# Batched softmax reciprocals, clamp folded into the Pool rounding, earlier third row tile of the second attention product, and reordered SP, DVE and Pool schedules

A Trainium2 kernel in raw Bass, reviewed for correctness before it was run.

## The reference

~~~python
import numpy as np
import jax
import jax.numpy as jnp
def _softmax(x, axis=-1):
    return jax.nn.softmax(x, axis=axis)
def _gelu(x):
    return jax.nn.gelu(x, approximate=True)
def _silu(x):
    return jax.nn.silu(x)
def _sigmoid(x):
    return jax.nn.sigmoid(x)
def _layernorm(x, axis=-1, eps=1e-05):
    m = jnp.mean(x, axis=axis, keepdims=True)
    v = jnp.var(x, axis=axis, keepdims=True)
    return (x - m) / jnp.sqrt(v + eps)
def _scatter_add(tgt, idx, src, axis=0):
    return tgt.at[idx].add(src)
def _segment_sum(src, seg, n):
    return jax.ops.segment_sum(src, seg, n)
kernel_name = 'mk_conv_attn_hybrid_d2_conv_nchw512_r2_f0da52'
def setup_inputs(seed: int=0):
    np.random.seed(seed)
    _w = jnp.asarray
    def _rec_inputs():
        import jax
        import jax.numpy as jnp
        _gk = jax.random.key(seed)
        x = 7.22e-05 + 1 * jax.random.normal(jax.random.fold_in(_gk, 1), (16, 256, 32, 32), jnp.float32)
        return x
    x = _rec_inputs()
    def _L0_conv_setup():
        import jax, jax.numpy as jnp
        import numpy as np
        GROUPS = 8
        EPS = 1e-05
        def group_norm(x, w, b, groups=GROUPS, eps=EPS):
            B, C, H, W = x.shape
            xg = x.reshape(B, groups, C // groups, H, W)
            mean = xg.mean(axis=(2, 3, 4), keepdims=True)
            var = xg.var(axis=(2, 3, 4), keepdims=True)
            xg = (xg - mean) * jax.lax.rsqrt(var + eps)
            x = xg.reshape(B, C, H, W)
            return x * w[None, :, None, None] + b[None, :, None, None]
        key = jax.random.key(seed)
        ks = jax.random.split(key, 7)
        C = 256
        x = jax.random.normal(ks[0], (16, C, 32, 32), dtype=jnp.float32)
        norm_w = jnp.ones((C,), dtype=jnp.float32)
        norm_b = jnp.zeros((C,), dtype=jnp.float32)
        s = 1.0 / np.sqrt(C)
        qkv_w = jax.random.uniform(ks[1], (3 * C, C), jnp.float32, -s, s)
        qkv_b = jax.random.uniform(ks[2], (3 * C,), jnp.float32, -s, s)
        proj_w = jax.random.uniform(ks[3], (C, C), jnp.float32, -s, s)
        proj_b = jax.random.uniform(ks[4], (C,), jnp.float32, -s, s)
        return {'x': x, 'norm_w': norm_w, 'norm_b': norm_b, 'qkv_w': qkv_w, 'qkv_b': qkv_b, 'proj_w': proj_w, 'proj_b': proj_b}
    _L0_conv_all = _L0_conv_setup()
    _L0_conv_in = {k: v for k, v in _L0_conv_all.items() if k in ('norm_w', 'norm_b', 'qkv_w', 'qkv_b', 'proj_w', 'proj_b')}
    del _L0_conv_all
    def _L1_attn_setup():
        import jax, jax.numpy as jnp
        import numpy as np
        EPS = 1e-12
        key = jax.random.key(seed)
        x = jax.random.normal(key, (8, 1024, 256), dtype=jnp.float32)
        return {'x': x}
    _L1_attn_all = _L1_attn_setup()
    _L1_attn_in = {k: v for k, v in _L1_attn_all.items() if k in ()}
    del _L1_attn_all
    def _L1_ffn_setup():
        import jax, jax.numpy as jnp
        import numpy as np
        IN_FEATURES = 256
        FEATURES = 256
        BATCH, SEQ = (8, 4096)
        def _ste(x_orig, y_proc):
            return x_orig + jax.lax.stop_gradient(y_proc - x_orig)
        key = jax.random.key(seed)
        kx, kw = jax.random.split(key)
        x = jax.random.normal(kx, (BATCH, SEQ, IN_FEATURES), dtype=jnp.float32)
        weight = jax.random.normal(kw, (IN_FEATURES, FEATURES), dtype=jnp.float32) / np.sqrt(IN_FEATURES)
        bias = jnp.zeros((FEATURES,), dtype=jnp.float32)
        return {'x': x, 'weight': weight, 'bias': bias}
    _L1_ffn_all = _L1_ffn_setup()
    _L1_ffn_in = {k: v for k, v in _L1_ffn_all.items() if k in ('weight', 'bias')}
    del _L1_ffn_all
    return {'x': x, 'L0_conv_norm_w': _L0_conv_in['norm_w'], 'L0_conv_norm_b': _L0_conv_in['norm_b'], 'L0_conv_qkv_w': _L0_conv_in['qkv_w'], 'L0_conv_qkv_b': _L0_conv_in['qkv_b'], 'L0_conv_proj_w': _L0_conv_in['proj_w'], 'L0_conv_proj_b': _L0_conv_in['proj_b'], 'L1_ffn_weight': _L1_ffn_in['weight'], 'L1_ffn_bias': _L1_ffn_in['bias']}
def reference(x, L0_conv_norm_w, L0_conv_norm_b, L0_conv_qkv_w, L0_conv_qkv_b, L0_conv_proj_w, L0_conv_proj_b, L1_ffn_weight, L1_ffn_bias):
    import jax
    import jax.numpy as jnp
    def _L0_conv_ref(x, norm_w, norm_b, qkv_w, qkv_b, proj_w, proj_b):
        import jax, jax.numpy as jnp
        import numpy as np
        GROUPS = 8
        EPS = 1e-05
        def group_norm(x, w, b, groups=GROUPS, eps=EPS):
            B, C, H, W = x.shape
            xg = x.reshape(B, groups, C // groups, H, W)
            mean = xg.mean(axis=(2, 3, 4), keepdims=True)
            var = xg.var(axis=(2, 3, 4), keepdims=True)
            xg = (xg - mean) * jax.lax.rsqrt(var + eps)
            x = xg.reshape(B, C, H, W)
            return x * w[None, :, None, None] + b[None, :, None, None]
        B, C, H, W = x.shape
        h_in = x
        xn = group_norm(x, norm_w, norm_b)
        qkv = jnp.einsum('oc,bchw->bohw', qkv_w, xn) + qkv_b[None, :, None, None]
        q, k, v = jnp.split(qkv, 3, axis=1)
        q = q.reshape(B, C, H * W)
        k = k.reshape(B, C, H * W)
        v = v.reshape(B, C, H * W)
        attn = jnp.einsum('bci,bcj->bij', q, k) / jnp.sqrt(jnp.asarray(C, x.dtype))
        attn = jax.nn.softmax(attn, axis=-1)
        out = jnp.einsum('bij,bcj->bci', attn, v).reshape(B, C, H, W)
        out = jnp.einsum('oc,bchw->bohw', proj_w, out) + proj_b[None, :, None, None]
        return h_in + out
    def _L1_attn_ref(x):
        import jax, jax.numpy as jnp
        import numpy as np
        EPS = 1e-12
        xn = x / (jnp.linalg.norm(x, axis=-1, keepdims=True) + EPS)
        scores = jnp.einsum('bid,bjd->bij', xn, xn)
        scores = scores * scores
        weights = jax.nn.softmax(scores, axis=-1)
        context = jnp.einsum('bij,bjd->bid', weights, x)
        return context
    def _L1_ffn_ref(x, weight, bias):
        import jax, jax.numpy as jnp
        import numpy as np
        IN_FEATURES = 256
        FEATURES = 256
        BATCH, SEQ = (8, 4096)
        def _ste(x_orig, y_proc):
            return x_orig + jax.lax.stop_gradient(y_proc - x_orig)
        weight_centered = weight - jnp.mean(weight)
        weight_bin = jnp.sign(weight_centered)
        weight_bin_ste = _ste(weight, weight_bin)
        scale_gamma = jnp.mean(jnp.abs(weight))
        effective_weight = weight_bin_ste * scale_gamma
        y = jnp.dot(x, effective_weight) + bias
        act_clipped = jnp.clip(y, -1.0, 1.0)
        quant_dequant = jnp.round(act_clipped * 7.0) / 7.0
        return _ste(y, quant_dequant)
    def _gn(v, G=32, eps=1e-05):
        B_, C_, H_, W_ = v.shape
        g = v.reshape(B_, G, C_ // G, H_, W_)
        m = jnp.mean(g, axis=(2, 3, 4), keepdims=True)
        s = jnp.var(g, axis=(2, 3, 4), keepdims=True)
        return ((g - m) / jnp.sqrt(s + eps)).reshape(v.shape)
    def _ln_c(v, eps=1e-06):
        m = jnp.mean(v, axis=1, keepdims=True)
        s = jnp.var(v, axis=1, keepdims=True)
        return (v - m) / jnp.sqrt(s + eps)
    def _ln_t(v, eps=1e-05):
        m = jnp.mean(v, axis=-1, keepdims=True)
        s = jnp.var(v, axis=-1, keepdims=True)
        return (v - m) / jnp.sqrt(s + eps)
    def _to_tokens(v):
        B_, C_, H_, W_ = v.shape
        return v.reshape(B_, C_, H_ * W_).transpose(0, 2, 1)
    def _from_tokens(t, like):
        B_, C_, H_, W_ = like.shape
        return t.transpose(0, 2, 1).reshape(B_, C_, H_, W_)
    x = _L0_conv_ref(x, L0_conv_norm_w, L0_conv_norm_b, L0_conv_qkv_w, L0_conv_qkv_b, L0_conv_proj_w, L0_conv_proj_b)
    t = _to_tokens(x)
    t = t + _L1_attn_ref(_ln_t(t))
    t = t + _L1_ffn_ref(_ln_t(t), L1_ffn_weight, L1_ffn_bias)
    x = _from_tokens(t, x)
    return x
_drawn_inputs = setup_inputs
def setup_inputs(seed=0):
    import zlib
    import numpy as np
    out = dict(_drawn_inputs(seed))
    spreads = {'L0_conv_norm_w': (1.0, 0.6), 'L0_conv_norm_b': (0.0, 0.1), 'L1_ffn_bias': (0.0, 0.1)}
    factors = {}
    for name, (base, spread) in spreads.items():
        noise = np.random.default_rng([zlib.crc32(name.encode()), seed]).standard_normal(out[name].shape)
        drawn = base * np.exp(spread * noise) if base else spread * noise
        out[name] = jnp.asarray(drawn.astype(out[name].dtype))
    for name, factor in factors.items():
        out[name] = (out[name] * factor).astype(out[name].dtype)
    return out
~~~

## The kernel before

This version passed the check below.

Parts that the change does not touch are left out, as marked.

~~~python
import math
from contextlib import ExitStack
import concourse.bass as bass
from concourse import mybir
F32 = mybir.dt.float32
F32R = mybir.dt.float32r
ALU = mybir.AluOpType
ACT = mybir.ActivationFunctionType
AX = mybir.AxisListType
P = 128
BANK = 512
Q = 32
GROUPS = 8
GN_EPS = 1e-5
LN_EPS = 1e-5
NORM_EPS = 1e-12
LEVELS = 7.0
ROUND = 1.5 * 2.0 ** 23
def build(nc, x, norm_w, norm_b, qkv_w, qkv_b, proj_w, proj_b, ffn_w, ffn_b, out):
    B, C, H, W = x.shape
    N = H * W
    KC = C // P
    NT = N // P
    HALF = N // 2
    HT = NT // 2
    ROOT_C = math.sqrt(C)
    DEEP = 4
    PARTS = [(J, 0, (J + 1) * P) for J in range(NT - 1)] + [(NT - 1, 0, HALF), (NT - 1, HALF, N)]
    NP = len(PARTS)
    SQ = P // Q
# ... lines 31 to 33 left out
    SENT = NT - 1
    SENT_OF = [(SENT + 1) // 2, SENT // 2]
    GROUP_OF = [g for g, (n0, n1) in enumerate(GROUPS1) for _ in range(n0, n1)]
# ... lines 37 to 44 left out
    with ExitStack() as ctx:
        def sb(name, shape, dt=F32):
            return ctx.enter_context(nc.sbuf_tensor(name, shape, dt))
        def ps(name, shape):
            return ctx.enter_context(nc.psum_tensor(name, shape, F32))
        def sem(name):
            return ctx.enter_context(nc.semaphore(name))
# ... lines 52 to 98 left out
        e_scratch = nc.dram_tensor("e_scratch", (NT, P, N), F32).ap()
        e2_scratch = nc.dram_tensor("e2_scratch", (len(E2G), P, (NT - 1) * P), F32).ap()
        ln2_scratch = nc.dram_tensor("ln2_scratch", (2, P, N), F32).ap()
        ln2_in = ln2_scratch.rearrange("h (q c) (b f) -> h b c q f", q=SQ, b=SQ)
        ln2_back = [expo[:, 2], expo[:, 3]]
        tok_scratch = nc.dram_tensor("tok_scratch", (2, P, N), F32).ap()
# ... lines 105 to 184 left out
        v_up = sem("v_up")
        v_hi_made = sem("v_hi_made")
        v_made = sem("v_made")
        s1_up = sem("s1_up")
        max_made = sem("max_made")
        e1_made = sem("e1_made")
        e1_turned = sem("e1_turned")
        e1_written = [sem("e1_written0"), sem("e1_written1")]
        e1_landed = [sem("e1_landed0"), sem("e1_landed1")]
        eT_hi_made = sem("eT_hi_made")
        eT_made = [sem("eT_made0"), sem("eT_made1")]
        eT_last_up = sem("eT_last_up")
        eT_last_hi_made = sem("eT_last_hi_made")
        eT_last_made = sem("eT_last_made")
        pv1_up = sem("pv1_up")
        t1_steps = sem("t1_steps")
        t1_made = sem("t1_made")
        ln1_stats_made = sem("ln1_stats_made")
        ln1_mv_made = sem("ln1_mv_made")
        ln1_pool = sem("ln1_pool")
        ln1_scale = sem("ln1_scale")
        ln1_made = sem("ln1_made")
        val_hi_made = sem("val_hi_made")
        val_made = sem("val_made")
        len_steps = sem("len_steps")
        cos_made = sem("cos_made")
        cosT_up = sem("cosT_up")
        cosT_hi_made = sem("cosT_hi_made")
        cosT_made = sem("cosT_made")
        s2_up = sem("s2_up")
        sq2_made = sem("sq2_made")
        e2_made = sem("e2_made")
        p_hi_made = sem("p_hi_made")
        p_made = sem("p_made")
        p_last_made = sem("p_last_made")
        e2_turned = sem("e2_turned")
        e2_written = [sem("e2_written0"), sem("e2_written1")]
# ... lines 222 to 225 left out
        t2_steps = sem("t2_steps")
        t2_made = sem("t2_made")
        ln2_stats_made = sem("ln2_stats_made")
        ln2_mv_made = sem("ln2_mv_made")
        ln2_pool = sem("ln2_pool")
        ln2_scale = sem("ln2_scale")
        ln2_made = sem("ln2_made")
        ln2_turned = sem("ln2_turned")
        ln2_written = [sem("ln2_written0"), sem("ln2_written1")]
        ln2_landed = [sem("ln2_landed0"), sem("ln2_landed1")]
        ln2T_up = sem("ln2T_up")
        ln2T_hi_made = sem("ln2T_hi_made")
        ln2T_made = sem("ln2T_made")
        y_up = sem("y_up")
        y_made = sem("y_made")
        clip_made = sem("clip_made")
        q_steps = sem("q_steps")
        q_made = sem("q_made")
        tT_up = sem("tT_up")
        out_made = sem("out_made")
        tok_turned = sem("tok_turned")
        tok_written = [sem("tok_written0"), sem("tok_written1")]
        tok_landed = [sem("tok_landed0"), sem("tok_landed1")]
        last_steps = sem("last_steps")
        last_out = sem("last_out")
        stored = [sem("stored0"), sem("stored1")]
        NORM_LOADS, FFN_LOADS = 16 * 2, 16 * 3
        block = ctx.enter_context(nc.Block())
        y_turn = [turn[:, m * HALF:(m + 1) * HALF] for m in range(KC)]
        y_wide = [wide[0][:, m * HALF:(m + 1) * HALF] for m in range(KC)]
        PLACES = dict(y=[y_turn, y_turn], tT=[turn, turn])
        LAST = dict(ln2T=[wide[1], turn], y=[y_wide, [narrow[0][:, :], narrow[1][:, :]]], tT=[wide[1], wide[0]])
        def tile(t):
            return slice(t * P, (t + 1) * P)
        def by_tile(a):
            return a.rearrange("p (n q t) -> p q n t", q=SQ, t=Q)
# ... lines 262 to 279 left out
        def _(sp):
# ... lines 281 to 283 left out
            def store(f, hf):
                sp.wait_ge(out_made, 2 * f + hf + 1)
                for k in range(KC):
                    sp.dma_start(out_quad_d[f, k, :, :, hf * P:(hf + 1) * P],
                                 y_sb[:, hf, k].rearrange("p (q f) -> p q f", q=SQ)).then_inc(stored[hf], 16)
            def store_last(hf, k):
                sp.wait_ge(last_out, KC * hf + k + 1)
                sp.dma_start(out_quad_d[B - 1, k, :, :, hf * P:(hf + 1) * P],
                             y_sb[:, hf, k].rearrange("p (q f) -> p q f", q=SQ)).then_inc(stored[hf], 16)
            def load_quads(b):
                for q in range(SQ):
# ... lines 295 to 313 left out
            def send(b, n):
                sp.wait_ge(e1_turned, SENT * b + n + 1)
                sp.dma_start(e_scratch[n], e_turned[:, n % 2]).then_inc(e1_written[n % 2], 16)
            def fetch(b, n):
                due = 16 * (SENT_OF[n % 2] * b + n // 2 + 1)
                sp.wait_ge(e1_written[n % 2], due)
# ... lines 320 to 353 left out
            def second(b, f):
# ... lines 355 to 357 left out
                fetch2(b, 0)
                if f is not None:
                    store(f, 1)
                send2(b, 1)
                send2(b, 2)
                fetch2(b, 1)
                send2(b, 3)
                fetch2(b, 2)
                send2(b, 4)
                fetch2(b, 3)
                fetch2(b, 4)
            def front(b, f):
                if f is not None:
                    for hf in range(2):
                        send_ln2(f, hf)
                        fetch_ln2(f, hf)
                for n in range(SENT - 2):
                    send(b, n)
                    if n < SENT - 3:
                        fetch(b, n)
                send(b, SENT - 2)
                fetch(b, SENT - 3)
                send(b, SENT - 1)
                fetch(b, SENT - 2)
                fetch(b, SENT - 1)
                if f is not None:
                    for hf in range(2):
                        send_tok(f, hf)
                    for hf in range(2):
                        fetch_tok(f, hf)
            reload(1)
            front(0, None)
            reload_quads(1)
            second(0, None)
            with sp.Fori(1, B - 1) as b:
                reload(b + 1)
                front(b, b - 1)
                reload_quads(b + 1)
                second(b, b - 1)
            front(B - 1, B - 2)
            second(B - 1, B - 2)
            for hf in range(2):
                for k in range(KC):
                    store_last(hf, k)
# ... lines 402 to 404 left out
        def _(pe):
# ... lines 406 to 476 left out
            def scores1(b, n):
                if n == 0:
                    pe.wait_ge(a_made, 2 * b + 2)
                if n >= 2:
                    pe.wait_ge(e1_made, NT * b + n - 1)
                halves = [slice(0, BANK), slice(BANK, N)]
                parts = []
# ... lines 484 to 487 left out
                three(parts, [wide[n % 2][:, s] for s in halves]).then_inc(s1_up, 1)
            def product(o, block_parts, value_hi, value_lo):
                w = value_hi(0).shape[-1]
                for j in range(NT):
# ... lines 492 to 496 left out
            def product1(b, n):
# ... lines 498 to 501 left out
                elif n == 3:
                    pe.wait_ge(e1_made, NT * b + 7)
                elif n == 4:
                    pe.wait_ge(e1_made, NT * b + 8)
                elif n in (5, 6, 7):
                    pe.wait_ge(t1_made, NT * b + n - 2)
# ... lines 508 to 514 left out
            def turn_last_e1(b):
                pe.wait_ge(e1_made, NT * b + NT)
                for j in range(NT):
                    mm = pe.transpose(turn[:, tile(j)], expo[:, (NT - 1) % DEEP, tile(j)], ident[:, :])
                mm.then_inc(eT_last_up, 1)
            def turn_cos(b, g):
                n0, n1 = GROUPS1[g]
                w = (n1 - n0) * P
                if g:
                    pe.wait_ge(cosT_made, N1 * b + g)
                else:
                    pe.wait_ge(t1_made, NT * b + 2)
# ... lines 527 to 532 left out
            def scores2(b, u):
                J, c0, c1 = PARTS[u]
                pe.wait_ge(cosT_made, N1 * b + GROUP_OF[J] + 1)
                if J < 2:
                    pe.wait_ge(e1_made, NT * b + NT - 1 + J)
                else:
                    pe.wait_ge(sq2_made, NP * b + J - 1)
# ... lines 540 to 549 left out
                three(parts, [wide[J % 2][:, o + s.start:o + s.stop] for s in cuts]).then_inc(s2_up, 1)
            def product2_block(b, n, j, first, last):
                if j < n:
                    g = E2G_OF[n]
                    pe.wait_ge(e2T_made[e2_slot(g)], 16 * (e2_count(b, g) + 1))
                hi, lo = prob[:, 0, j, tile(n)], prob[:, 1, j, tile(n)]
                w = C + 2
                o = out2[n % 4]
                pe.matmul(o[:, 0:w], hi, val[:, j, 0:w], start=j == first, stop=False)
                pe.matmul(o[:, 0:C], hi, val[:, j, w:w + C], start=False, stop=False, skip_group_check=True)
                mm = pe.matmul(o[:, 0:w], lo, val[:, j, 0:w], start=False, stop=j == last)
                if j == last:
                    mm.then_inc(pv2_up, 1)
            def products2_begin(b):
                pe.wait_ge(t1_made, NT * b + 6)
                pe.wait_ge(val_made, N1 * b + 1)
                pe.wait_ge(p_made, (NT - 1) * b + 2)
                product2_block(b, 0, 0, 0, 7)
                product2_block(b, 0, 1, 0, 7)
                product2_block(b, 1, 1, 1, 7)
            def products2_end(b):
                pe.wait_ge(val_made, N1 * b + N1)
                for j in range(2, NT):
                    if j == NT - 2:
                        product2_block(b, 1, 0, 1, 7)
                    if j < NT - 1:
                        pe.wait_ge(p_made, (NT - 1) * b + j + 1)
                    else:
                        pe.wait_ge(p_last_made, 2 * b + 1)
                    for n in (0, 1):
                        product2_block(b, n, j, n, 7)
            def product2(b, n):
                if n >= 4:
                    pe.wait_ge(t2_made, NT * b + n - 3)
                elif n == 3:
                    pe.wait_ge(cosT_made, N1 * b + N1)
                if n == HT:
                    pe.wait_ge(p_last_made, 2 * b + 2)
                for j in range(NT):
                    product2_block(b, n, j, 0, 7)
            def turn_ln2(f, hf, places):
                for t in range(HT):
                    pe.wait_ge(ln2_made, NT * f + HT * hf + t + 1)
                    for k in range(KC):
                        mm = pe.transpose(places["ln2T"][hf][:, k * HALF + t * P:k * HALF + (t + 1) * P],
                                          ln2[:, HT * hf + t, tile(k)], ident[:, :])
                mm.then_inc(ln2T_up, 1)
            def ffn(f, hf):
# ... lines 598 to 621 left out
            def front(b, f, more):
# ... lines 623 to 645 left out
                if f is not None:
                    pe.wait_ge(y_made, 4 * f + 2)
                    ffn(f, 1)
                scores1(b, 4)
# ... lines 650 to 661 left out
                if f is not None:
                    pe.wait_ge(y_made, 4 * f + 4)
                turn_last_e1(b)
                product1(b, 4)
# ... lines 666 to 668 left out
                product1(b, 6)
                turn_cos(b, 1)
                product1(b, 7)
                scores2(b, 2)
                turn_cos(b, 2)
                scores2(b, 3)
                products2_begin(b)
                scores2(b, 4)
                turn_cos(b, 3)
                scores2(b, 5)
                scores2(b, 6)
                scores2(b, 7)
                scores2(b, 8)
            def back(b):
                products2_end(b)
                for n in range(2, NT):
                    product2(b, n)
            pe.wait_ge(consts_made, 3)
            group_means(0)
            group_vars(0)
            for k in range(KC):
                query_weights(k)
            prepare()
            pe.wait_ge(prep_dve, 3)
            front(0, None, True)
            with pe.Fori(1, B - 1) as b:
                back(b - 1)
                front(b, b - 1, True)
            back(B - 2)
            front(B - 1, B - 2, False)
            f = B - 1
            products2_end(f)
            for n in range(2, NT - 1):
                product2(f, n)
            pe.wait_ge(sq2_made, NP * f + NP)
            turn_ln2(f, 0, LAST)
            product2(f, NT - 1)
            ffn_last(f, 0, LAST)
            turn_ln2(f, 1, LAST)
            turn_t(f, 0, LAST)
            pe.wait_ge(y_made, 4 * f + KC)
            turn_t(f, 1, LAST)
            ffn_last(f, 1, LAST)
        @block.scalar
        def _(act):
            def normalise(b, k, again):
                act.wait_ge(gn_scale, b + 1)
                if again:
# ... lines 717 to 733 left out
            def exp1(b, n):
                act.wait_ge(max_made, NT * b + n + 1)
                if n >= DEEP:
                    act.wait_ge(e1_turned, SENT * b + n - DEEP + 1)
                act.activation(expo[:, n % DEEP], wide[n % 2][:, :], ACT.Exp, bias=neg_max[:, n:n + 1],
                               accum_out=row_sum1[:, n:n + 1]).then_inc(e1_made, 1)
            def e1T_hi(b, n):
                act.wait_ge(e1_landed[n % 2], 16 * SQ * (SENT_OF[n % 2] * b + n // 2 + 1))
# ... lines 742 to 749 left out
            def layer_norm1(b, g):
                n0, n1 = GROUPS1[g]
                act.wait_ge(ln1_scale, N1 * b + g + 1)
                if g >= 2:
                    act.wait_ge(val_made, N1 * b + min(g - 1, 2))
                for n in range(n0, n1):
                    act.activation(ln_x[:, n % DEEP], tok[:, n], ACT.Identity, bias=ln_shift[:, n:n + 1],
# ... lines 757 to 762 left out
            def unit_rows(b, g):
                n0, n1 = GROUPS1[g]
                act.wait_ge(len_steps, 3 * (N1 * b + g + 1))
                act.wait_ge(ln1_made, NT * b + n1)
                if g >= 2:
                    act.wait_ge(cosT_up, N1 * b + min(g - 1, 2))
                for n in range(n0, n1):
                    act.activation(cos_x[:, n % DEEP], ln_x[:, n % DEEP], ACT.Copy, scale=len_i[:, n:n + 1]
# ... lines 771 to 775 left out
            def cosT_hi(b, g):
                n0, n1 = GROUPS1[g]
                w = (n1 - n0) * P
                act.wait_ge(cosT_up, N1 * b + g + 1)
                act.activation(tokT_hi[:, :, n0 * P:n1 * P], narrow[1][:, 0:KC * w].rearrange("p (k t) -> p k t", k=KC),
                               ACT.Copy).then_inc(cosT_hi_made, 1)
            def square2(b, u):
# ... lines 783 to 786 left out
                elif J < DEEP:
                    act.wait_ge(e1_turned, SENT * b + DEEP + J + 1)
                if J >= DEEP:
                    act.wait_ge(p_made, (NT - 1) * b + J - DEEP + 1)
# ... lines 791 to 818 left out
            def ffn_out(f, hf, reuse):
# ... lines 820 to 822 left out
                for m in range(KC):
                    act.activation(by_quad(y_sb[:, hf, m]), by_tile(PLACES["y"][hf][m]), ACT.Identity,
                                   bias=ffn_b_c[:, m:m + 1], scale=w_mean[:, 1:2]).then_inc(y_made, 1)
            def ffn_out_last(f, hf, places):
                act.wait_ge(stored[hf], 16 * KC * f)
                for m in range(KC):
                    act.wait_ge(y_up, 2 * f + KC * hf + m + 1)
                    act.activation(by_quad(y_sb[:, hf, m]), by_tile(places["y"][hf][m]), ACT.Identity,
                                   bias=ffn_b_c[:, m:m + 1], scale=w_mean[:, 1:2]).then_inc(y_made, 1)
            def front(b, f, more, reuse=True):
                if f is not None:
# ... lines 834 to 946 left out
        def _(dve):
            def aside(semaphore, value):
                dve.wait_ge(semaphore, value)
                dve.memset(carrier[:, :], 0.0)
# ... lines 951 to 953 left out
            def prepare():
# ... lines 955 to 958 left out
                g = wide[0][:, 0:KC * C].rearrange("p (k c) -> p k c", k=KC)
                dve.tensor_scalar(qk_hi[:, :, :], g, scale, None, ALU.mult).then_inc(prep_dve, 1)
                dve.wait_ge(prep_dve, 2)
                dve.scalar_tensor_tensor(qk_lo[:, :, :], g, scale, qk_hi[:, :, :].bitcast(F32),
                                         ALU.mult, ALU.subtract).then_inc(prep_dve, 1)
                dve.wait_ge(qkv_b_loaded, 16)
                for o in range(KC):
# ... lines 966 to 969 left out
                dve.wait_ge(prep_pe, 3)
                dve.tensor_scalar(a_bias[:, :], narrow[1][:, 0:KC], scale, None, ALU.mult).then_inc(prep_dve, 1)
                first_norm_lo(1)
                dve.wait_ge(prep_pe, 4)
# ... lines 974 to 979 left out
                dve.tensor_tensor(out_bias[:, :], narrow[0][:, 0:C], out_bias[:, :], ALU.add
                                  ).then_inc(prep_dve, 1)
                dve.tensor_reduce(w_sum[:, 0:1], ffn_ld, AX.XY, ALU.add).then_inc(prep_dve, 1)
            def weight_means():
                dve.wait_ge(prep_pe, 6)
# ... lines 985 to 1007 left out
            def gn_variance(b):
                dve.wait_ge(gn_var_up, b + 1)
                dve.tensor_scalar(gn_v[:, :], gn_up, GN_EPS, None, ALU.add).then_inc(gn_var, 1)
            def x_tokens(b, g):
                dve.wait_ge(quad_biased, 2 * b + g + 1)
# ... lines 1013 to 1015 left out
            def query_lo(b, m):
                dve.wait_ge(a_hi_made, 2 * b + m + 1)
                dve.scalar_tensor_tensor(a_lo[:, m], wide[m][:, :], a_bias[:, m:m + 1], a_hi[:, m].bitcast(F32),
                                         ALU.add, ALU.subtract).then_inc(a_made, 1)
            def value_lo(b, p):
                dve.wait_ge(v_hi_made, 4 * b + p + 1)
                dve.tensor_sub(v[:, 2 * p:2 * p + 2, C:2 * C], narrow[p % 2][:, :].rearrange("p (t c) -> p t c", t=2),
                               v[:, 2 * p:2 * p + 2, 0:C].bitcast(F32)).then_inc(v_made, 1)
            def row_max(b, n):
                dve.wait_ge(s1_up, NT * b + n + 1)
                dve.tensor_reduce(neg_max[:, n:n + 1], wide[n % 2][:, :], AX.X, ALU.max, negate=True
                                  ).then_inc(max_made, 1)
            def e1_turn(b, n, f=None):
                dve.wait_ge(e1_made, NT * b + n + 1)
                if f is not None:
                    dve.wait_ge(ln2_written[n], 16 * (f + 1))
                if n >= 2:
                    dve.wait_ge(e1_written[n % 2], 16 * (SENT_OF[n % 2] * b + n // 2))
                dve.transpose(e_turned[:, n % 2].rearrange("p (q n t) -> p n q t", q=SQ, n=NT),
                              expo[:, n % DEEP].rearrange("p (n q t) -> p n q t", q=SQ, n=NT)).then_inc(e1_turned, 1)
            def e1T_lo(b, n):
                dve.wait_ge(eT_hi_made, SENT * b + n + 1)
                dve.tensor_sub(eT_lo[n].rearrange("p (n i t) -> p n i t", n=NT, i=SQ),
                               e_back[:, n % 2].rearrange("p i (n t) -> p n i t", n=NT),
                               eT_hi[n].rearrange("p (n i t) -> p n i t", n=NT, i=SQ).bitcast(F32)
                               ).then_inc(eT_made[n % 2], 16)
            def e1T_last_lo(b):
                dve.wait_ge(eT_last_hi_made, b + 1)
                dve.tensor_sub(eT_lo[NT - 1], turn[:, :], eT_hi[NT - 1].bitcast(F32)).then_inc(eT_last_made, 1)
            def residual1(b, n):
                i = NT * b + n
                dve.wait_ge(pv1_up, i + 1)
                dve.reciprocal(inv_sum1[:, n:n + 1], row_sum1[:, n:n + 1]).then_inc(t1_steps, 1)
                dve.wait_ge(t1_steps, i + 1)
                if n == 0:
                    for g in range(2):
                        dve.wait_ge(quad_turned[g], 16 * SENT_OF[g] * (b + 1))
                dve.scalar_tensor_tensor(tok[:, n], out1[n][:, 0:C], inv_sum1[:, n:n + 1], x_tok[:, n],
                                         ALU.mult, ALU.add).then_inc(t1_made, 1)
                dve.wait_ge(t1_made, i + 1)
                dve.bn_stats(ln_stats[:, n, :], tok[:, n]).then_inc(ln1_stats_made, 1)
                aside(ln1_stats_made, i + 1)
                dve.bn_aggr(ln_mv[:, n, :], ln_stats[:, n, :]).then_inc(ln1_mv_made, 1)
            def cosT_lo(b, g):
                n0, n1 = GROUPS1[g]
                w = (n1 - n0) * P
                dve.wait_ge(cosT_hi_made, N1 * b + g + 1)
                dve.tensor_sub(tokT_lo[:, :, n0 * P:n1 * P], narrow[1][:, 0:KC * w].rearrange("p (k t) -> p k t", k=KC),
                               tokT_hi[:, :, n0 * P:n1 * P].bitcast(F32)).then_inc(cosT_made, 1)
# ... lines 1065 to 1068 left out
            def e2_last_lo(b, u):
                J, c0, c1 = PARTS[u]
                dve.wait_ge(p_hi_made, NP * b + u + 1)
                dve.tensor_sub(prob[:, 1, J, c0:c1], expo[:, J % DEEP, c0:c1],
                               prob[:, 0, J, c0:c1].bitcast(F32)).then_inc(p_last_made, 1)
            def e2_turn(b, J):
                g, m = E2G_OF[J], e2_first(J)
# ... lines 1076 to 1091 left out
            def residual2(b, n):
                i = NT * b + n
                dve.wait_ge(pv2_up, i + 1)
                dve.reciprocal(inv_sum2[:, n:n + 1], out2[n % 4][:, C:C + 1]).then_inc(t2_steps, 1)
                dve.wait_ge(t2_steps, i + 1)
                dve.scalar_tensor_tensor(tok[:, n], out2[n % 4][:, 0:C], inv_sum2[:, n:n + 1], tok[:, n],
                                         ALU.mult, ALU.add).then_inc(t2_made, 1)
                dve.wait_ge(t2_made, i + 1)
                dve.bn_stats(ln2_stats[:, n, :], tok[:, n]).then_inc(ln2_stats_made, 1)
                aside(ln2_stats_made, i + 1)
                dve.bn_aggr(ln2_mv[:, n, :], ln2_stats[:, n, :]).then_inc(ln2_mv_made, 1)
            def ln2_turn(f, hf):
                dve.wait_ge(ln2_made, NT * f + HT * (hf + 1))
                dve.wait_ge(xn_hi_made, KC * f + KC + hf + 1)
                dve.wait_ge(xn_lo_made, KC * f + KC + hf + 1)
# ... lines 1107 to 1117 left out
                        lo, ln2_back[hf].rearrange("p (q k n t) -> p k n q t", q=SQ, k=KC, t=Q)[:, k], hi.bitcast(F32))
                last.then_inc(ln2T_made, 1)
            def ln2T_lo_last(f, hf, places):
                half = slice(hf * HALF, (hf + 1) * HALF)
                for k in range(KC):
                    dve.wait_ge(ln2T_hi_made, 2 * f + KC * hf + k + 1)
                    dve.tensor_sub(tokT_lo[:, k, half], places["ln2T"][hf][:, k * HALF:(k + 1) * HALF],
                                   tokT_hi[:, k, half].bitcast(F32)).then_inc(ln2T_made, 1)
            def tok_turn(f, hf):
                dve.wait_ge(t2_made, NT * f + HT * (hf + 1))
                for k in range(KC):
                    last = dve.transpose(
                        tok_squares[hf].rearrange("p (c k n t) -> p k n c t", c=SQ, k=KC, t=Q)[:, k],
                        tok[:, HT * hf:HT * (hf + 1), tile(k)].rearrange("p n (c t) -> p n c t", t=Q))
                last.then_inc(tok_turned, 1)
            def clip(f, hf):
                dve.wait_ge(y_made, 4 * f + 2 * hf + 2)
                dve.tensor_scalar(y_sb[:, hf], y_sb[:, hf], 1.0, -1.0, ALU.min, ALU.max).then_inc(clip_made, 1)
            def round_last(f, hf, m):
                y, i = y_sb[:, hf, m], 3 * (KC * hf + m)
                dve.wait_ge(y_made, 4 * f + KC * hf + m + 1)
                dve.tensor_scalar(y, y, 1.0, -1.0, ALU.min, ALU.max).then_inc(last_steps, 1)
                dve.wait_ge(last_steps, i + 1)
                dve.tensor_scalar(y, y, LEVELS, ROUND, ALU.mult, ALU.add).then_inc(last_steps, 1)
                dve.wait_ge(last_steps, i + 2)
                dve.tensor_scalar(y, y, -ROUND, 1.0 / LEVELS, ALU.add, ALU.mult).then_inc(last_steps, 1)
            def output_last(hf, m, places):
                dve.wait_ge(tT_up, hf + 1)
                dve.wait_ge(last_steps, 3 * (KC * hf + m + 1))
                y = by_quad(y_sb[:, hf, m])
                dve.tensor_tensor(y, by_tile(places["tT"][hf][:, m * HALF:(m + 1) * HALF]), y, ALU.add
                                  ).then_inc(last_out, 1)
            def output(f, hf):
                dve.wait_ge(tok_landed[hf], 16 * SQ * (f + 1))
                dve.wait_ge(q_made, 2 * f + hf + 1)
                y = y_sb[:, hf].rearrange("p k (q f) -> p k q f", q=SQ)
                dve.tensor_tensor(y, tok_squares[hf].rearrange("p (q k f) -> p k q f", q=SQ, k=KC), y, ALU.add
                                  ).then_inc(out_made, 1)
            def front(b, f, more):
# ... lines 1157 to 1167 left out
                value_lo(b, 0)
                value_lo(b, 1)
                if f is None:
                    dve.wait_ge(prep_act, 2)
                x_tokens(b, 0)
                row_max(b, 0)
                if f is not None:
                    ln2T_lo(f, 0)
                e1_turn(b, 0, f)
                row_max(b, 1)
                x_tokens(b, 1)
                e1_turn(b, 1, f)
                value_lo(b, 2)
                value_lo(b, 3)
                if more:
                    gn_sums(b + 1, 1)
                if f is not None:
                    ln2T_lo(f, 1)
                row_max(b, 2)
                if f is not None:
                    clip(f, 0)
                e1_turn(b, 2)
                e1T_lo(b, 0)
                row_max(b, 3)
                if more:
                    gn_deviation(b + 1)
                e1_turn(b, 3)
                e1T_lo(b, 1)
                if f is not None:
                    clip(f, 1)
                row_max(b, 4)
                if more:
                    gn_variance(b + 1)
                if f is not None:
                    tok_turn(f, 0)
                e1_turn(b, 4)
                residual1(b, 0)
                row_max(b, 5)
                e1T_lo(b, 2)
                e1_turn(b, 5)
                residual1(b, 1)
                row_max(b, 6)
                e1T_lo(b, 3)
                e1_turn(b, 6)
                row_max(b, 7)
                e1T_lo(b, 4)
                if f is not None:
                    tok_turn(f, 1)
                cosT_lo(b, 0)
                e1T_lo(b, 5)
                residual1(b, 2)
                residual1(b, 3)
                e1T_lo(b, 6)
                e1T_last_lo(b)
                residual1(b, 4)
                residual1(b, 5)
                e2_hi(b, 0)
                e2_hi(b, 1)
                residual1(b, 6)
                cosT_lo(b, 1)
                if f is not None:
                    output(f, 0)
                residual1(b, 7)
                cosT_lo(b, 2)
                if f is None:
                    signs()
                e2_turn(b, 1)
                e2_hi(b, 2)
                e2_turn(b, 2)
                if f is not None:
                    dve.wait_ge(len_steps, 3 * N1 * (b + 1))
                    output(f, 1)
                e2_hi(b, 3)
# ... lines 1241 to 1297 left out
        def _(pool):
# ... lines 1299 to 1330 left out
            def norm_lo(b, k):
                pool.wait_ge(xn_hi_made, KC * b + k + 1)
                pool.tensor_sub(xn_lo[:, k], x_norm[:, k], xn_hi[:, k].bitcast(F32)).then_inc(xn_lo_made, 1)
            def coefficients(i, rows, group, mv_made, mv, v, inv, neg, shift, steps, scale_made):
                n0, n1 = group
                cols, one = slice(n0, n1), slice(0, n1 - n0)
                pool.wait_ge(mv_made, rows)
                pool.tensor_add(v[:, cols], mv[:, cols, 1], ln_eps[:, one]).then_inc(steps, 1)
                pool.tensor_mul(neg[:, cols], mv[:, cols, 0], minus_one[:, one]).then_inc(steps, 1)
# ... lines 1340 to 1356 left out
            def lengths(b, g):
# ... lines 1358 to 1363 left out
                pool.tensor_tensor(len_i[:, cols], len_e[:, cols], minus_one[:, one], ALU.pow).then_inc(len_steps, 1)
            def value_lo(b, g):
                n0, n1 = GROUPS1[g]
                r0 = n0 % DEEP
                pool.wait_ge(val_hi_made, N1 * b + g + 1)
                pool.tensor_sub(val[:, n0:n1, C + 2:2 * C + 2], ln_x[:, r0:r0 + n1 - n0],
                                val[:, n0:n1, 0:C].bitcast(F32)).then_inc(val_made, 1)
            def e2_lo(b, J):
                row = slice(0, (J + 1) * P)
                pool.wait_ge(p_hi_made, NP * b + J + 1)
                if J < 2:
                    pool.wait_ge(pv1_up, NT * b + 6)
                pool.tensor_sub(prob[:, 1, J, row], expo[:, J % DEEP, row], prob[:, 0, J, row].bitcast(F32)
                                ).then_inc(p_made, 1)
            def bias_quads(b, g):
                pool.wait_ge(quad_loaded, 16 * SQ * (b + 1))
                pool.tensor_tensor(e_back[:, g], e_back[:, g],
                                   quad_bias[:, SQ * g:SQ * (g + 1), 0:1].broadcast_to([P, SQ, NT * Q]),
                                   ALU.add).then_inc(quad_biased, 1)
            def layer_norm2(b, g):
                coefficients(N2 * b + g, NT * b + GROUPS2[g][1], GROUPS2[g], ln2_mv_made, ln2_mv, ln2_v, ln2_r,
                             ln2_neg, ln2_shift, ln2_pool, ln2_scale)
            def aside(hf, semaphore, value):
                pool.wait_ge(semaphore, value)
                pool.tensor_mul(carrier_p[:, hf:hf + 1], ones[:, 0:1], ones[:, 0:1])
            def quantise(f, hf):
                i = 2 * f + hf
                aside(hf, clip_made, i + 1)
                pool.tensor_scalar(y_sb[:, hf], y_sb[:, hf], LEVELS, ROUND, ALU.mult, ALU.add).then_inc(q_steps, 1)
                aside(hf, q_steps, i + 1)
                pool.tensor_scalar(y_sb[:, hf], y_sb[:, hf], -ROUND, 1.0 / LEVELS, ALU.add, ALU.mult
                                   ).then_inc(q_made, 1)
            def front(b, f, more):
                if f is not None:
                    quantise(f, 0)
                if f is not None:
                    quantise(f, 1)
                if more:
                    gn_coefficients(b + 1)
                layer_norm1(b, 0)
                lengths(b, 0)
                value_lo(b, 0)
                layer_norm1(b, 1)
                lengths(b, 1)
                layer_norm1(b, 2)
                lengths(b, 2)
                value_lo(b, 1)
                e2_lo(b, 0)
                e2_lo(b, 1)
                layer_norm1(b, 3)
                lengths(b, 3)
                value_lo(b, 2)
                e2_lo(b, 2)
                e2_lo(b, 3)
                e2_lo(b, 4)
                value_lo(b, 3)
                e2_lo(b, 5)
                e2_lo(b, 6)
            def back(b, more):
                if more:
                    for k in range(KC):
                        norm_lo(b + 1, k)
# ... lines 1426 to 1443 left out
_INS = ['x', 'L0_conv_norm_w', 'L0_conv_norm_b', 'L0_conv_qkv_w', 'L0_conv_qkv_b', 'L0_conv_proj_w',
        'L0_conv_proj_b', 'L1_ffn_weight', 'L1_ffn_bias']
def kernel(**inputs):
# ... lines 1447 to 1452 left out
    for name in _INS:
        a = np.ascontiguousarray(inputs[name])
        arrays[f"in_{name}"] = a
        args.append(nc.dram_tensor(f"in_{name}", a.shape, mb.dt.from_np(a.dtype), kind="ExternalInput").ap())
    shape = arrays["in_x"].shape
    out = nc.dram_tensor("out", shape, mb.dt.from_np(np.dtype("float32")), kind="ExternalOutput").ap()
# ... lines 1459 to 1461 left out
~~~

## The change

The change removes short serial steps from the Vector engine and fills waits elsewhere. The eight per-tile reciprocals of the first softmax become two four-column ones. Except in the last batch, the FFN clamp leaves DVE: Pool now scales and rounds, then clamps at ±7, then divides. PE starts row tile 2 of the second attention product while it waits for the last value group, and the SP, DVE and Pool orders are adjusted so that data already available is used sooner.

~~~diff
--- before.py
+++ after.py
@@ -196,9 +196,9 @@
         eT_last_up = sem("eT_last_up")
         eT_last_hi_made = sem("eT_last_hi_made")
         eT_last_made = sem("eT_last_made")
         pv1_up = sem("pv1_up")
-        t1_steps = sem("t1_steps")
+        inv1_made = sem("inv1_made")
         t1_made = sem("t1_made")
         ln1_stats_made = sem("ln1_stats_made")
         ln1_mv_made = sem("ln1_mv_made")
         ln1_pool = sem("ln1_pool")
@@ -237,9 +237,8 @@
         ln2T_hi_made = sem("ln2T_hi_made")
         ln2T_made = sem("ln2T_made")
         y_up = sem("y_up")
         y_made = sem("y_made")
-        clip_made = sem("clip_made")
         q_steps = sem("q_steps")
         q_made = sem("q_made")
         tT_up = sem("tT_up")
         out_made = sem("out_made")
@@ -372,19 +371,16 @@
                         send_ln2(f, hf)
                         fetch_ln2(f, hf)
                 for n in range(SENT - 2):
                     send(b, n)
-                    if n < SENT - 3:
-                        fetch(b, n)
+                    fetch(b, n)
                 send(b, SENT - 2)
-                fetch(b, SENT - 3)
                 send(b, SENT - 1)
                 fetch(b, SENT - 2)
                 fetch(b, SENT - 1)
                 if f is not None:
                     for hf in range(2):
                         send_tok(f, hf)
-                    for hf in range(2):
                         fetch_tok(f, hf)
             reload(1)
             front(0, None)
             reload_quads(1)
@@ -567,18 +563,24 @@
                 product2_block(b, 0, 0, 0, 7)
                 product2_block(b, 0, 1, 0, 7)
                 product2_block(b, 1, 1, 1, 7)
             def products2_end(b):
-                pe.wait_ge(val_made, N1 * b + N1)
+                pe.wait_ge(val_made, N1 * b + N1 - 1)
                 for j in range(2, NT):
                     if j == NT - 2:
+                        for i in range(2, j):
+                            product2_block(b, 2, i, 2, 1)
+                        pe.wait_ge(val_made, N1 * b + N1)
                         product2_block(b, 1, 0, 1, 7)
                     if j < NT - 1:
                         pe.wait_ge(p_made, (NT - 1) * b + j + 1)
                     else:
                         pe.wait_ge(p_last_made, 2 * b + 1)
                     for n in (0, 1):
                         product2_block(b, n, j, n, 7)
+                pe.wait_ge(p_last_made, 2 * b + 1)
+                for j in (NT - 2, NT - 1, 0, 1):
+                    product2_block(b, 2, j, 2, 1)
             def product2(b, n):
                 if n >= 4:
                     pe.wait_ge(t2_made, NT * b + n - 3)
                 elif n == 3:
@@ -680,9 +682,9 @@
                 scores2(b, 7)
                 scores2(b, 8)
             def back(b):
                 products2_end(b)
-                for n in range(2, NT):
+                for n in range(3, NT):
                     product2(b, n)
             pe.wait_ge(consts_made, 3)
             group_means(0)
             group_vars(0)
@@ -697,9 +699,9 @@
             back(B - 2)
             front(B - 1, B - 2, False)
             f = B - 1
             products2_end(f)
-            for n in range(2, NT - 1):
+            for n in range(3, NT - 1):
                 product2(f, n)
             pe.wait_ge(sq2_made, NP * f + NP)
             turn_ln2(f, 0, LAST)
             product2(f, NT - 1)
@@ -1041,13 +1043,16 @@
                                ).then_inc(eT_made[n % 2], 16)
             def e1T_last_lo(b):
                 dve.wait_ge(eT_last_hi_made, b + 1)
                 dve.tensor_sub(eT_lo[NT - 1], turn[:, :], eT_hi[NT - 1].bitcast(F32)).then_inc(eT_last_made, 1)
+            def inverse_sums(b, h):
+                rows = slice(HT * h, HT * (h + 1))
+                dve.wait_ge(e1_made, NT * b + HT * (h + 1))
+                dve.reciprocal(inv_sum1[:, rows], row_sum1[:, rows]).then_inc(inv1_made, 1)
             def residual1(b, n):
                 i = NT * b + n
                 dve.wait_ge(pv1_up, i + 1)
-                dve.reciprocal(inv_sum1[:, n:n + 1], row_sum1[:, n:n + 1]).then_inc(t1_steps, 1)
-                dve.wait_ge(t1_steps, i + 1)
+                dve.wait_ge(inv1_made, 2 * b + n // HT + 1)
                 if n == 0:
                     for g in range(2):
                         dve.wait_ge(quad_turned[g], 16 * SENT_OF[g] * (b + 1))
                 dve.scalar_tensor_tensor(tok[:, n], out1[n][:, 0:C], inv_sum1[:, n:n + 1], x_tok[:, n],
@@ -1129,11 +1134,8 @@
                     last = dve.transpose(
                         tok_squares[hf].rearrange("p (c k n t) -> p k n c t", c=SQ, k=KC, t=Q)[:, k],
                         tok[:, HT * hf:HT * (hf + 1), tile(k)].rearrange("p n (c t) -> p n c t", t=Q))
                 last.then_inc(tok_turned, 1)
-            def clip(f, hf):
-                dve.wait_ge(y_made, 4 * f + 2 * hf + 2)
-                dve.tensor_scalar(y_sb[:, hf], y_sb[:, hf], 1.0, -1.0, ALU.min, ALU.max).then_inc(clip_made, 1)
             def round_last(f, hf, m):
                 y, i = y_sb[:, hf, m], 3 * (KC * hf + m)
                 dve.wait_ge(y_made, 4 * f + KC * hf + m + 1)
                 dve.tensor_scalar(y, y, 1.0, -1.0, ALU.min, ALU.max).then_inc(last_steps, 1)
@@ -1183,19 +1185,16 @@
                     gn_sums(b + 1, 1)
                 if f is not None:
                     ln2T_lo(f, 1)
                 row_max(b, 2)
-                if f is not None:
-                    clip(f, 0)
                 e1_turn(b, 2)
                 e1T_lo(b, 0)
                 row_max(b, 3)
                 if more:
                     gn_deviation(b + 1)
+                inverse_sums(b, 0)
                 e1_turn(b, 3)
                 e1T_lo(b, 1)
-                if f is not None:
-                    clip(f, 1)
                 row_max(b, 4)
                 if more:
                     gn_variance(b + 1)
                 if f is not None:
@@ -1210,16 +1209,17 @@
                 e1T_lo(b, 3)
                 e1_turn(b, 6)
                 row_max(b, 7)
                 e1T_lo(b, 4)
-                if f is not None:
-                    tok_turn(f, 1)
+                inverse_sums(b, 1)
+                residual1(b, 2)
                 cosT_lo(b, 0)
+                residual1(b, 3)
                 e1T_lo(b, 5)
-                residual1(b, 2)
-                residual1(b, 3)
                 e1T_lo(b, 6)
                 e1T_last_lo(b)
+                if f is not None:
+                    tok_turn(f, 1)
                 residual1(b, 4)
                 residual1(b, 5)
                 e2_hi(b, 0)
                 e2_hi(b, 1)
@@ -1386,13 +1386,15 @@
             def aside(hf, semaphore, value):
                 pool.wait_ge(semaphore, value)
                 pool.tensor_mul(carrier_p[:, hf:hf + 1], ones[:, 0:1], ones[:, 0:1])
             def quantise(f, hf):
-                i = 2 * f + hf
-                aside(hf, clip_made, i + 1)
+                i = 2 * (2 * f + hf)
+                aside(hf, y_made, 4 * f + 2 * hf + 2)
                 pool.tensor_scalar(y_sb[:, hf], y_sb[:, hf], LEVELS, ROUND, ALU.mult, ALU.add).then_inc(q_steps, 1)
                 aside(hf, q_steps, i + 1)
-                pool.tensor_scalar(y_sb[:, hf], y_sb[:, hf], -ROUND, 1.0 / LEVELS, ALU.add, ALU.mult
+                pool.tensor_scalar(y_sb[:, hf], y_sb[:, hf], -ROUND, LEVELS, ALU.add, ALU.min).then_inc(q_steps, 1)
+                aside(hf, q_steps, i + 2)
+                pool.tensor_scalar(y_sb[:, hf], y_sb[:, hf], -LEVELS, 1.0 / LEVELS, ALU.max, ALU.mult
                                    ).then_inc(q_made, 1)
             def front(b, f, more):
                 if f is not None:
                     quantise(f, 0)
@@ -1404,11 +1406,11 @@
                 lengths(b, 0)
                 value_lo(b, 0)
                 layer_norm1(b, 1)
                 lengths(b, 1)
+                value_lo(b, 1)
                 layer_norm1(b, 2)
                 lengths(b, 2)
-                value_lo(b, 1)
                 e2_lo(b, 0)
                 e2_lo(b, 1)
                 layer_norm1(b, 3)
                 lengths(b, 3)
~~~

## The check

The check is the build for the chip, then a run in the instruction-level simulator with its race detector on. The run must end, and the outputs must be finite and agree with the reference within bounds. The ways it can end:

A. it passes
B. a data race: two accesses to the same memory (SBUF, PSUM or DRAM) that nothing orders, a PSUM bank conflict among them
C. a semaphore race: a wait that different increments can meet, or an increment or clear that is not ordered with a wait and can change what the wait sees
D. deadlock or hang: instructions wait on each other for ever, whether the build finds the cycle, the simulator stops, or the run times out
E. NaN or inf turns up in an output or on the way
F. wrong values: finite, but they differ from the reference by more than the check allows
G. a read of memory that was never written or still holds another tile's data, or an access out of bounds
H. the build refuses the kernel: no space, an operand or instruction that the hardware rules do not allow, or a check of the builder such as low-precision accumulation
I. the chip stops the program with an error

## The review, before the run

**Softmax reciprocals.** ACT writes `row_sum1[:, n]` in `exp1` and increments `e1_made`.
- `inverse_sums(b, h)` waits for `NT*b + 4(h+1)`, which covers all four columns it reads.
- `inv1_made` rises by 2 per batch. Tiles 0..3 wait for 2b+1 and tiles 4..7 for 2b+2, so the counts match on every trip.
- The next batch's `exp1` overwrites `row_sum1` only after a later `row_max`, which follows on DVE.
- `inverse_sums(b, 0)` sits before `e1_turn(b, 3)`, which has the same wait. `inverse_sums(b, 1)` needs `exp1(b, 7)`, whose `row_max(b, 7)` and `e1_turned` 7b+4 are already behind it on DVE.

**`tok` reuse.** `tok_turn(f, 1)` reads `tok[:, 4:8]` of the previous batch. It now runs later, but still before `residual1(b, 4)` writes `tok[:, 4]`. Tiles 2 and 3, which moved ahead of it, touch other columns.
- The old `t1_steps` self-wait also drained DVE between each turn and the following write. Only program order does that now, and it is a write after a read on one in-order engine.

**DVE order.** `residual1(b, 2)` now precedes `cosT_lo(b, 0)`. This would lock only if PE needed `cosT_made` before `product1(b, 2)`. PE's `turn_cos(b, 0)` waits on `t1_made` 8b+2, and the first `scores2` calls appear to come after `product1(b, 4)`.

**Clamp.** `quantise` waits for `y_made` 4f+2hf+2, the count the removed `clip` used.
- `q_steps` rises by 4 per f. With `i = 2*(2f+hf)` the waits are i+1 and i+2, for example 1, 2, 3, 4 at f=0.
- `output` still waits on `q_made`.
- Rounding before clamping at ±7 gives the same result as clamping at ±1 first, because the bounds are integers after scaling.
- The `tokT_lo` write in `cosT_lo` is still after the FFN reads, through `turn_cos` and `cosT_hi_made`.

**Early row tile 2.** The blocks run in order j = 2,3,4,5,6,7,0,1, with `start` at 2 and `stop` at 1.
- `cosT` puts KC*w columns in the 512-column `narrow[1]`, so each group has at most two tiles. Four groups over eight tiles means two each, and `val_made` 4b+3 covers j ≤ 5.
- `p_made` 7b+6 is already met when j=2..5 run. Blocks 6 and 7 follow `p_made` 7b+7, `val_made` 4b+4 and `p_last_made` 2b+1. Columns 256..383 lie in the first half of row 7.
- Blocks 0 and 1 keep their `e2T_made` wait inside `product2_block`.
- `pv2_up` still rises for tiles 0, 1, 2 in that order, and both callers now start at 3.

**PSUM for `out2[2]`.** `product2(b, 2)` had no bank wait before. The `LAST` placement suggests that `out2` lives in `turn` and `narrow`.
- `val_made` 4b+3 comes from Pool after `layer_norm1(b, 3)`, so all of `residual1` is finished.
- `eT_last_made` precedes `t1_made` 8b+6, so `turn` has been read. `narrow[1]` looks like tile 3's bank, guarded by `cosT_made`.
- The Trainium skill's PSUM page says a starting matmul clears the written bits of its bank and quadrants. One bank per open group avoids that.

**SP.** `fetch(b, 4)` before `send(b, 5)` needs only its own write and an `e_back` slot freed by `e1T_lo(b, 2)`, which does not depend on that send. Each `e1_written` parity has one DMA in flight. `fetch_tok(f, 0)` uses its own half's semaphores and scratch.

**Least trusted place.** Pool's `value_lo(b, 1)` now precedes `layer_norm1(b, 2)` and waits for `val_hi_made` 4b+2. If ACT ran its `layer_norm1(b, 2)` before value group 1, the two would wait on each other. ACT's order is not shown. Group 1 needs only `residual1(b, 3)` while group 2 needs `residual1(b, 5)`, and group 0 already has this order on Pool, so the safe order is likely.

Chances: A 0.71, B 0.09, C 0.02, D 0.11, E 0.01, F 0.02, G 0.02, H 0.02, I 0.00.

Forecast: A

## The result

The version failed with a data race.

~~~text
RaceCondition: Single-core race (core 0)
WRITE(tok) without proper synchronization with prior op READ(tok) which is DVE instruction #219, but this WRITE is only synchronized with DVE instructions through #217.
Prior Instruction I-4631 : DVE StreamTranspose wait:S[t2_made]>=R[DVE_tmp_4413] out=[dt.float32@ln2_set:[[2048, 128], [32, 4], [256, 4], [1, 32]]] in=[dt.float32@tok_set:[[2048, 128], [256, 4], [1, 128]]] 
Current Instruction I-4646 : DVE TensorScalarPtr wait:S[quad_turned1]>=R[DVE_tmp_4643] out=[dt.float32@tok_set:[[2048, 128], [1, 256]]] in=[dt.float32@narrow0_set:[[512, 128], [1, 256]], dt.float32@inv_sum1_set:[[8, 128], [1, 1]], dt.float32@x_tok_set:[[2048, 128], [1, 256]]] op0=AluOpType.mult reverse0=False op1=AluOpType.add reverse1=False apply_transpose=False is_tensor_scalar_addr=False is_scalar_tensor_tensor=True is_tensor_tensor_scan=False negate_second_output=False  update:S[t1_made]++1
~~~

## The repair

A later version passed the same check. Against the failing version:

~~~diff
--- before.py
+++ after.py
@@ -1042,20 +1042,22 @@
                                eT_hi[n].rearrange("p (n i t) -> p n i t", n=NT, i=SQ).bitcast(F32)
                                ).then_inc(eT_made[n % 2], 16)
             def e1T_last_lo(b):
                 dve.wait_ge(eT_last_hi_made, b + 1)
                 dve.tensor_sub(eT_lo[NT - 1], turn[:, :], eT_hi[NT - 1].bitcast(F32)).then_inc(eT_last_made, 1)
             def inverse_sums(b, h):
                 rows = slice(HT * h, HT * (h + 1))
                 dve.wait_ge(e1_made, NT * b + HT * (h + 1))
                 dve.reciprocal(inv_sum1[:, rows], row_sum1[:, rows]).then_inc(inv1_made, 1)
-            def residual1(b, n):
+            def residual1(b, n, f=None):
                 i = NT * b + n
+                if f is not None:
+                    dve.wait_ge(tok_turned, 2 * f + n // HT + 1)
                 dve.wait_ge(pv1_up, i + 1)
                 dve.wait_ge(inv1_made, 2 * b + n // HT + 1)
                 if n == 0:
                     for g in range(2):
                         dve.wait_ge(quad_turned[g], 16 * SENT_OF[g] * (b + 1))
                 dve.scalar_tensor_tensor(tok[:, n], out1[n][:, 0:C], inv_sum1[:, n:n + 1], x_tok[:, n],
                                          ALU.mult, ALU.add).then_inc(t1_made, 1)
                 dve.wait_ge(t1_made, i + 1)
                 dve.bn_stats(ln_stats[:, n, :], tok[:, n]).then_inc(ln1_stats_made, 1)
@@ -1194,38 +1196,38 @@
                 inverse_sums(b, 0)
                 e1_turn(b, 3)
                 e1T_lo(b, 1)
                 row_max(b, 4)
                 if more:
                     gn_variance(b + 1)
                 if f is not None:
                     tok_turn(f, 0)
                 e1_turn(b, 4)
-                residual1(b, 0)
+                residual1(b, 0, f)
                 row_max(b, 5)
                 e1T_lo(b, 2)
                 e1_turn(b, 5)
                 residual1(b, 1)
                 row_max(b, 6)
                 e1T_lo(b, 3)
                 e1_turn(b, 6)
                 row_max(b, 7)
                 e1T_lo(b, 4)
                 inverse_sums(b, 1)
                 residual1(b, 2)
                 cosT_lo(b, 0)
                 residual1(b, 3)
                 e1T_lo(b, 5)
                 e1T_lo(b, 6)
                 e1T_last_lo(b)
                 if f is not None:
                     tok_turn(f, 1)
-                residual1(b, 4)
+                residual1(b, 4, f)
                 residual1(b, 5)
                 e2_hi(b, 0)
                 e2_hi(b, 1)
                 residual1(b, 6)
                 cosT_lo(b, 1)
                 if f is not None:
                     output(f, 0)
                 residual1(b, 7)
                 cosT_lo(b, 2)
~~~

## Which parts matter

Each of these was run through the same check:

- only the part of the repair at lines 1051 to 1053 (from `def residual1(b, n):`) of the failing version: failed with a data race, as before
- the repair without its part at lines 1203 to 1203 (from `residual1(b, 0)`) of the failing version: failed with a data race, as before
- the repair without its part at lines 1222 to 1222 (from `residual1(b, 4)`) of the failing version: failed with a data race, as before

## Why

**The fault.** `tok_turn(f, 0)` reads `tok[:, 0:4]`, the previous batch's tokens. `residual1(b, 0)` then writes `tok[:, 0]` for the new batch. Both run on DVE, and after the change no wait in between shows that the read has finished.

The message names this pair:
- The prior instruction is a `StreamTranspose` with `wait:S[t2_made]` that reads four `tok` tiles of 128 columns; no offset is printed. The `t2_made` wait stands ahead of the first transpose, and the tile written, tile 0, lies in half 0. That makes it the k = 0 transpose of `tok_turn(f, 0)`.
- The current instruction updates `t1_made`, as the write in `residual1` does, and waits on `quad_turned1`, which in `residual1` only the `n == 0` branch does.

**What ordered the two before.** The old `residual1` issued `dve.reciprocal(...).then_inc(t1_steps, 1)` and then `dve.wait_ge(t1_steps, i + 1)`. That reciprocal came after `tok_turn(f, 0)` in DVE order. Waiting for its completion therefore also covered the transposes. It looked like a fence for `inv_sum1`, but it carried the write-after-read order on `tok` as well.

**What replaced it.** The new wait is `dve.wait_ge(inv1_made, 2 * b + n // HT + 1)`, which is 2b+1 for n = 0. `inverse_sums(b, 0)` meets it, and that runs before `e1_turn(b, 3)`, ahead of `tok_turn(f, 0)`. It says nothing about the transposes.

**The numbers.** With `f` set and `more` true, the printed DVE order is `row_max(b, 4)`, `gn_variance(b + 1)`, the two transposes, `e1_turn(b, 4)`, `residual1(b, 0)`.
- If only datapath instructions are counted, #219 is the first transpose, #218 is `gn_variance` and #217 is `row_max(b, 4)`.
- `e1_turn(b, 4)` waits for `e1_made` 8b+5. `exp1(b, 4)` supplies that after waiting for `max_made` 8b+5, which is `row_max(b, 4)`.
- So the proven order reaches #217 and stops short of #219. The numbering is an inference, but it fits the message exactly.

**The second half.** `tok_turn(f, 1)` now stands directly before `residual1(b, 4)`, whose waits are `pv1_up` and `inv1_made` 2b+2. The reciprocal behind the latter also ran earlier. At its old place, the `t1_made` self-waits of `residual1(b, 2)` and `(b, 3)` would have come in between and covered it (not run). This half thus needs both the lost wait and the move, while half 0 needs only the lost wait.

**The repair.** `residual1` gains `dve.wait_ge(tok_turned, 2 * f + n // HT + 1)`, and two calls pass `f`.
- `tok_turned` rises once per half. The waits are 2f+1 before tile 0 and 2f+2 before tile 4.
- Tiles 1..3 and 5..7 follow in DVE order and need no wait of their own.
- The increment sits on the k = 1 transpose, and the passing run shows that the check accepts it for k = 0 too.

The runs of parts agree. The new parameter alone emits no wait, because `f` defaults to `None`, and it fails. Leaving out either call also fails, so both halves were exposed. The wait is on the reader's own completion, so it is a cure and does not merely silence the check.

The repair touches nothing in the Pool rounding, the early row tile 2 or the SP order, and the repaired version passes with them in place.

**Not settled.** The loop trip is not printed. The runs without one call report a race "as before", but their messages are not printed.

## On a chip

Nothing shown settles whether this does harm on a chip. The Trainium skill's VectorE page measures stale data between two DVE instructions for a read after a write, and there one intervening DVE op removes it; this is a write after a read, with two DVE ops between the named pair but none between the second transpose of `tok_turn(f, 1)` and the write of `tok[:, 4]`. If such a write did overtake the transpose, previous-batch tokens would be corrupted without an error.

## The review in hindsight

The review found the exact mechanism and then dismissed it: "The old `t1_steps` self-wait also drained DVE between each turn and the following write. Only program order does that now, and it is a write after a read on one in-order engine." It assumed without checking that program order on DVE counts as synchronisation for a write after a read. It then put B at 0.09 and forecast A.

The code gave reason to doubt this. The kernel puts explicit waits between its DVE instructions, for example `dve.wait_ge(t1_made, i + 1)` before `bn_stats` and the `last_steps` waits in `round_last`. Those examples guard a read after a write, so they were a hint and not a proof. `tok_turned` was already being incremented, so the missing wait was one line away. Having seen the old wait as a drain, the review needed to list what else now reaches past the transposes: `inv1_made` 2b+1 comes from before `e1_turn(b, 3)`, and `e1_made` 8b+5 reaches back only to `row_max(b, 4)`.

It also raised the point under the moved `tok_turn(f, 1)`. Its words "each turn" take in `tok_turn(f, 0)`, but it did not trace that half, which had not moved and is the one the message names.

The least trust went to Pool's `value_lo(b, 1)`, which the repair leaves unchanged.

## What to carry to other kernels

When a change removes a same-engine self-wait or moves its producer earlier, list every earlier access that the wait covered, not only the operand it was named for. A wait that is met by an instruction earlier in the queue says nothing about the completion of instructions issued after that one. In this check, program order on DVE did not order a write after a read, so for each reused buffer check that some wait or explicit drain before the write covers the completion of every earlier reader, even where reader and writer both run on DVE. Check code that did not move as well, because it may have depended on the removed wait.
